# A change to a kernel

A Trainium2 kernel in raw Bass. Each change is traced through the code before it is run; then its result is given, and at the end why.

## The inputs

From the reference program:

~~~python
kernel_name = 'mk_adj_resnorm_d4_adj_r2_c228e2'
~~~

The reference program's inputs, by name, type and shape:

~~~text
x: float32 [4096, 64]
adj: int32 [4096, 4096]
L0_gnn_entity_embs: float32 [4096, 64]
L0_gnn_W: float32 [64, 64]
L0_gnn_a: float32 [128, 1]
L1_gnn_W: float32 [64, 64]
L1_gnn_a: float32 [128, 1]
L2_gnn_a: float32 [128, 1]
L3_gnn_a: float32 [128, 1]
~~~

## The kernel

This version passes the check below.

~~~python
from contextlib import ExitStack
import concourse.bass as bass
from concourse import mybir
ALU = mybir.AluOpType
ACT = mybir.ActivationFunctionType
AX = mybir.AxisListType
F32 = mybir.dt.float32
BF16 = mybir.dt.bfloat16
U8 = mybir.dt.uint8
I32 = mybir.dt.int32
RMAX = bass.bass_isa.ReduceOp.max
P = 128
SLOPE = (0.2, 0.2, 0.01, 0.2)
ELU, NONE, RELU = "elu", "none", "relu"
OUTPUT = (ELU, ELU, NONE, RELU)
EPS = 1e-5
ROWS_AT = (2, 4, 14, 22)
FAST_RANGE = 60.0
TINY = 1e-38
MAGIC = float(0x5F3759DF)
def build(nc, x, adj, ent, W0, a0, W1, a1, a2, a3, out):
    N, F = x.shape
    NB = N // P
    SB = 4
    NS = NB // SB
    CW = SB * P
    F1 = F + 1
    RING = 4
    CHUNK = 1024
    NCH = N // CHUNK
    LAYERS = 4
    HALF = N // 2
    TR = 4
    MR = 8
    HB = NB // 2
    ctx = ExitStack()
    with ctx:
        def sb(name, shape, dt):
            return ctx.enter_context(nc.sbuf_tensor(name, shape, dt))
        def ps(name):
            return ctx.enter_context(nc.psum_tensor(name, [P, 512], F32))
        def sem(name):
            return ctx.enter_context(nc.semaphore(name))
        h = [sb("h0", [P, NB, F1], F32), sb("h1", [P, NB, F1], F32)]
        agg = sb("agg", [P, NB, F1], F32)
        tmp = sb("tmp", [P, NB, F1], F32)
        identf = sb("identf", [P, P], F32)
        identb = sb("identb", [P, P], BF16)
        onesf = sb("onesf", [P, P], F32)
        picks = sb("picks", [65, P], BF16)
        wmat = sb("wmat", [F, 2, F], F32)
        acol = sb("acol", [F, LAYERS, 2], F32)
        arep = sb("arep", [F, P], F32)
        wt = sb("wt", [F, 2, F], F32)
        wrow = sb("wrow", [P, LAYERS, 2, F], F32)
        E = sb("E", [F1, 2, F1], F32)
        colsum = sb("colsum", [F1, P], F32)
        meanrow = sb("meanrow", [P, F1], F32)
        scol = sb("scol", [P, NB], F32)
        dcol = sb("dcol", [P, NB], F32)
        ycol = sb("ycol", [P, NB], F32)
        st = sb("st", [P, 8, NB], F32)
        ext = sb("ext", [P, 4], F32)
        exta = sb("exta", [P, 4], F32)
        drow = sb("drow", [P, N], F32)
        nat = sb("nat", [P, 2, SB, N], BF16)
        junk = sb("junk", [P, CHUNK], BF16)
        rmax = sb("rmax", [P, SB, NCH], F32)
        sm = sb("sm", [P, 8, SB], F32)
        diag = sb("diag", [P, 2, SB, P], F32)
        xrow = sb("xrow", [P, CW], F32)
        s2hi = sb("s2hi", [65, CW], BF16)
        s2r = sb("s2r", [65, CW], F32)
        s2mid = sb("s2mid", [65, CW], BF16)
        s2rows = sb("s2rows", [65, CW], BF16)
        U = sb("U", [P, RING, CW], F32)
        stg = sb("stg", [P, 2, NB, CW], U8)
        numT = sb("numT", [F1, CW], F32)
        numF = sb("numF", [P, HALF], F32)
        choice = sb("choice", [P, 1], I32)
        qcol = sb("qcol", [P, NB], F32)
        wcol = sb("wcol", [P, NB], F32)
        rcol = sb("rcol", [P, NB], F32)
        VW = sb("VW", [P, NB, F], F32)
        MT = sb("MT", [F, 2 * F], F32)
        EF = sb("EF", [P, 2, F1], F32)
        T = nat[:, 0].rearrange("p k j -> p (k j)").bitcast(F32).rearrange("p (t i) -> p t i", t=TR)
        mring = stg[:, 0].rearrange("p b i -> p (b i)").rearrange("p (t i) -> p t i", i=HALF)
        Wp = [ps(f"Wp{i}") for i in range(RING)]
        acc = ps("acc")
        rowp = [ps("rowp0"), ps("rowp1")]
        natp = ps("natp")
        maskT = nc.dram_tensor("maskT", [P, NB * N], U8, kind="Internal").ap()
        loaded = sem("loaded")
        consts = sem("consts")
        setup_pe = sem("setup_pe")
        setup_dve = sem("setup_dve")
        setup_act = sem("setup_act")
        hready = sem("hready")
        out_ready = sem("out_ready")
        adj_v = adj.rearrange("(p b) j -> b p j", b=NB)
        nat_j = nat[:, :, :, :].rearrange("p h k (j b) -> p h k b j", b=NB)
        drow_b = drow[:, :].rearrange("p (j b) -> p b j", b=NB)
        x_v = x.rearrange("(p b) f -> p b f", b=NB)
        ent_v = ent.rearrange("(p b) f -> p b f", b=NB)
        out_v = out.rearrange("(p b) f -> p b f", b=NB)
        mask_v = maskT.rearrange("p (b i) -> p b i", b=NB)
        first_path_sem = sem("paths")
        path = {n: sem(n) for n in (
            "diag_d", "drow_mm", "drow_ok", "cs_mm", "cs_ok", "mr_mm", "mr_ok",
            "landed0", "landed1", "landed2", "landed3", "landed4", "landed5", "landed6", "landed7",
            "binned", "diag_ok", "rows_mm", "rows_ev", "rows_ok", "turned", "saved", "stored0", "stored1",
            "w_full", "u_full", "p_full", "acc_full", "numt_ok", "nat_mm", "agg_ok",
            "f_in", "f_exp", "f_vw", "f_diag", "f_rmm", "f_row", "f_t", "f_pv", "f_num",
            "f_nat") + tuple(f"f_mask{i}" for i in range(MR))}
        L = [path | {n: sem(f"{n}_{l}") for n in (
            "ext_ready", "ext_all", "choice", "elu_in", "elu_out", "layer", "left", "go")} for l in range(LAYERS)]
        block = ctx.enter_context(nc.Block())
        def src(l):
            return 1 if l == 0 else (l + 1) % 2
        def res(l):
            return 0 if l == 0 else (l + 1) % 2
        def dst(l):
            return 0 if l == 0 else l % 2
        def branch(eng, l, general, fast):
            if l == 0:
                general(l)
                return
            eng.wait_ge(L[l]["choice"], 1)
            eng.wait_ge(L[l - 1]["go"], 1)
            narrow = eng.value_load(choice[0:1, 0:1], min_val=0, max_val=1)
            with eng.If(narrow):
                fast(l)
            with eng.Else():
                general(l)
        @block.sync
        def _(sp):
            sp.dma_start(h[0][:, :, 0:F], x_v).then_inc(loaded, 16)
            sp.dma_start(h[1][:, :, 0:F], ent_v).then_inc(loaded, 16)
            sp.dma_start(wmat[:, 0, :], W0).then_inc(loaded, 16)
            sp.dma_start(wmat[:, 1, :], W1).then_inc(loaded, 16)
            for l, a in enumerate((a0, a1, a2, a3)):
                for t in range(2):
                    sp.dma_start(acol[:, l, t:t + 1], a[F * t:F * t + F, :]).then_inc(loaded, 16)
            def general(l):
                S = L[l]
                for half in range(2):
                    sp.sem_inc(S[f"stored{half}"], 16)
                with sp.Fori(0, N - 2 * CW + 1, 2 * CW) as i0:
                    for half in range(2):
                        sp.wait_ge(S["saved"], i0 + (half + 1) * CW)
                        sp.dma_start(mask_v[:, :, bass.ds(i0 + half * CW, CW)], stg[:, half]).then_inc(
                            S[f"stored{half}"], 16)
                for half in range(2):
                    sp.wait_ge(S[f"stored{half}"], 16 + 16 * NS // 2)
            def fast(l):
                S = L[l]
                for half in range(2):
                    with sp.Fori(0, NB * N - MR * N + 1, MR * N) as at:
                        for u in range(MR):
                            first = sp.compute_val(at + (u * N + HALF * half))
                            sp.wait_ge(S["f_t"], at // N + half * NB + u + 1)
                            sp.dma_start(mring[:, u], maskT[:, bass.ds(first, HALF)]).then_inc(
                                S[f"f_mask{u}"], 16)
            for l in range(LAYERS):
                S = L[l]
                branch(sp, l, general, fast)
                sp.wait_ge(S["left"], 4)
                for n in path.values():
                    sp.sem_clear(n)
                sp.drain().then_inc(S["go"], 1)
            sp.wait_ge(L[LAYERS - 1]["layer"], 1)
            sp.dma_start(out_v, h[dst(LAYERS - 1)][:, :, 0:F]).then_inc(out_ready, 16)
            sp.wait_ge(out_ready, 16)
        @block.gpsimd
        def _(pool):
            nc.gpsimd.memset(identf[:], 0.0).then_inc(consts, 1)
            pool.wait_ge(consts, 1)
            nc.gpsimd.affine_select(out=identf[:], in_=identf[:], compare_op=ALU.not_equal, fill=1.0, base=0,
                                    pattern=[[-1, P]], channel_multiplier=1).then_inc(consts, 1)
            def general(l):
                S = L[l]
                def load(s, half):
                    for k in range(SB):
                        pool.dma_start(nat[:, half, k, :], adj_v[s * SB + k]).then_inc(
                            S[f"landed{half * SB + k}"], 16)
                load(0, 0)
                with pool.Fori(0, NS // 2) as J:
                    pool.wait_ge(S["turned"], J * 2 * NB + NB)
                    load(J * 2 + 1, 1)
                    pool.wait_ge(S["turned"], J * 2 * NB + 2 * NB)
                    load((J * 2 + 2) % NS, 0)
            def fast(l):
                S = L[l]
                pool.wait_ge(S["f_exp"], 2)
                nc.gpsimd.tensor_tensor(VW[:, :, 0:F - 1], h[src(l)][:, :, 0:F - 1],
                                        wcol[:, :].unsqueeze(2).to_broadcast([P, NB, F - 1]),
                                        ALU.mult).then_inc(S["f_vw"], 1)
            for l in range(LAYERS):
                S = L[l]
                pool.wait_ge(S["ext_ready"], 1)
                nc.gpsimd.partition_all_reduce(exta[:, 0:2], ext[:, 0:2], P, RMAX).then_inc(S["ext_all"], 1)
                branch(pool, l, general, fast)
                pool.drain().then_inc(S["left"], 1)
        @block.tensor
        def _(pe):
            pe.wait_ge(setup_dve, 1)
            for m in range(2):
                nc.tensor.matmul(rowp[0][0:F, F * m:F * m + F], wmat[:, m, :], identf[0:F, 0:F],
                                 start=True, stop=True).then_inc(setup_pe, 1)
            for l in range(LAYERS):
                for t in range(2):
                    n = 2 * l + t
                    pe.wait_ge(setup_dve, 2 + n)
                    rhs = wt[:, l, :] if l < 2 else identf[0:F, 0:F]
                    nc.tensor.matmul(rowp[1][:, 0:F], arep[:, :], rhs, start=True, stop=True).then_inc(setup_pe, 1)
            pe.wait_ge(setup_dve, 2 + 2 * LAYERS)
            for m in range(2):
                nc.tensor.matmul(rowp[0][:, F * m:F * m + F], MT[:, :], wmat[:, 1, :] if m else identf[0:F, 0:F],
                                 start=True, stop=True).then_inc(setup_pe, 1)
            def colsums(l):
                S = L[l]
                V = h[src(l)]
                e = E[:, 1 if l == 1 else 0, :]
                for b in range(NB):
                    mm = nc.tensor.matmul(natp[0:F1, 0:P], V[:, b, :], onesf[:, :], start=(b == 0), stop=(b == NB - 1))
                mm.then_inc(S["cs_mm"], 1)
                pe.wait_ge(S["cs_ok"], 1)
                nc.tensor.matmul(natp[:, 0:F1], colsum[:, :], e, start=True, stop=True).then_inc(S["mr_mm"], 1)
            def fast(l):
                S = L[l]
                e = 1 if l == 1 else 0
                def rows(c):
                    pe.wait_ge(S["f_diag"], c + 1)
                    if c >= 2:
                        pe.wait_ge(S["f_row"], c - 1)
                    nc.tensor.matmul(rowp[c % 2][:, :], onesf[:, :], diag[:, c % 2], start=True,
                                     stop=True).then_inc(S["f_rmm"], 1)
                def tile(half, b):
                    n = half * NB + b
                    pe.wait_ge(S["f_t"], MR + n + 1)
                    for c in range(SB):
                        a = F * (c % 2)
                        mm = nc.tensor.matmul(Wp[2 * half + c // 2][a:a + F, :], VW[:, b, :],
                                              T[:, n % TR, CW * c:CW * c + CW], start=(b == 0), stop=(b == NB - 1))
                    mm.then_inc(S["f_pv"], 1)
                def natural(half):
                    pe.wait_ge(S["f_num"], 2 * half + 2)
                    for c in range(SB):
                        if c >= 2 or half:
                            pe.wait_ge(S["f_nat"], SB * half + c - 1)
                        a = F * (c % 2)
                        for k in range(SB):
                            at = CW * (c // 2) + P * k
                            mm = nc.tensor.matmul((natp, acc)[c % 2][:, F1 * k:F1 * k + F1],
                                                  numF[a:a + F, at:at + P], EF[a:a + F, e, :], start=True, stop=True)
                        mm.then_inc(S["nat_mm"], 1)
                for c in range(4):
                    rows(c)
                pe.wait_ge(S["f_vw"], 2)
                pe.sem_inc(S["f_pv"], TR)
                for b in range(NB):
                    tile(0, b)
                    if b in ROWS_AT:
                        rows(SB + ROWS_AT.index(b))
                    if b == 26:
                        colsums(l)
                for b in range(NB):
                    tile(1, b)
                    if b == 4:
                        pe.wait_ge(S["mr_ok"], 1)
                        natural(0)
                natural(1)
            def general(l):
                S = L[l]
                V = h[src(l)]
                e = E[:, 1 if l == 1 else 0, :]
                pe.sem_inc(S["turned"], NB)
                colsums(l)
                for c in range(N // CW):
                    pe.wait_ge(S["diag_d"], c + 1)
                    if c >= 2:
                        pe.wait_ge(S["drow_ok"], c - 1)
                    nc.tensor.matmul(rowp[c % 2][:, :], onesf[:, :], diag[:, c % 2], start=True, stop=True).then_inc(
                        S["drow_mm"], 1)
                with pe.Fori(0, NS // 2) as J:
                    for half in range(2):
                        s = J * 2 + half
                        pe.wait_ge(S["diag_ok"], s + 1)
                        for q in range(2):
                            mm = nc.tensor.matmul(rowp[q][:, :], onesf[:, :], diag[:, q], start=True, stop=True)
                        mm.then_inc(S["rows_mm"], 1)
                        pe.wait_ge(S["binned"], s * SB + SB)
                        for t in range(NB + 3):
                            if t < NB:
                                for k in range(SB):
                                    mm = nc.tensor.matmul(Wp[t % RING][:, P * k:P * k + P], nat_j[:, half, k, t, :],
                                                          identb[:, :], start=(k == 0), stop=True,
                                                          skip_group_check=True)
                                mm.then_inc(S["turned"], 1)
                            if 0 <= t - 1 < NB:
                                if t == 1:
                                    pe.wait_ge(S["rows_ok"], s + 1)
                                pe.wait_ge(S["saved"], (s * NB + t) * (CW // NB))
                                nc.tensor.matmul(Wp[(t - 1) % RING][:, :], picks[:, :], s2rows[:, :], start=False,
                                                 stop=True, skip_group_check=True).then_inc(S["w_full"], 1)
                            if 0 <= t - 3 < NB:
                                b = t - 3
                                pe.wait_ge(S["p_full"], s * NB + b + 1)
                                mm = nc.tensor.matmul(acc[0:F1, :], V[:, b, :], U[:, b % RING, :], start=(b == 0),
                                                      stop=(b == NB - 1))
                        mm.then_inc(S["acc_full"], 1)
                        pe.wait_ge(S["numt_ok"], s + 1)
                        for k in range(SB):
                            mm = nc.tensor.matmul(natp[:, F1 * k:F1 * k + F1], numT[:, P * k:P * k + P], e,
                                                  start=True, stop=True)
                        mm.then_inc(S["nat_mm"], 1)
            for l in range(LAYERS):
                pe.wait_ge(hready, l + 1)
                branch(pe, l, general, fast)
                pe.drain().then_inc(L[l]["left"], 1)
        @block.scalar
        def _(act):
            def colsums(l):
                S = L[l]
                act.wait_ge(S["cs_mm"], 1)
                nc.scalar.activation(colsum[:, :], natp[0:F1, 0:P], ACT.Copy).then_inc(S["cs_ok"], 1)
                act.wait_ge(S["mr_mm"], 1)
                nc.scalar.activation(meanrow[:, :], natp[:, 0:F1], ACT.Copy).then_inc(S["mr_ok"], 1)
            def fast(l):
                S = L[l]
                act.wait_ge(S["f_in"], 1)
                nc.scalar.activation(qcol[:, :], st[:, 0, :], ACT.Exp, scale=1.0 - SLOPE[l]).then_inc(S["f_exp"], 1)
                nc.scalar.activation(wcol[:, :], st[:, 0, :], ACT.Exp, scale=SLOPE[l]).then_inc(S["f_exp"], 1)
                nc.scalar.activation(rcol[:, :], st[:, 1, :], ACT.Exp, scale=SLOPE[l] - 1.0).then_inc(S["f_exp"], 1)
                act.wait_ge(S["f_exp"], 2)
                nc.scalar.activation(VW[:, :, F - 1:F], wcol[:, :].unsqueeze(2), ACT.Copy).then_inc(S["f_vw"], 1)
                def rows(c):
                    act.wait_ge(S["f_rmm"], c + 1)
                    nc.scalar.activation(drow[:, CW * c:CW * c + CW], rowp[c % 2][:, :], ACT.Copy).then_inc(
                        S["f_row"], 1)
                for c in range(8):
                    rows(c)
                colsums(l)
                for half in range(2):
                    act.wait_ge(S["f_pv"], TR + NB * (half + 1))
                    for b in range(2):
                        nc.scalar.activation(numF[:, CW * b:CW * b + CW], Wp[2 * half + b][:, :],
                                             ACT.Copy).then_inc(S["f_num"], 1)
                    for c in range(SB):
                        act.wait_ge(S["nat_mm"], SB * half + c + 1)
                        s0 = SB * (SB * half + c)
                        nc.scalar.activation(agg[:, s0:s0 + SB, :], (natp, acc)[c % 2][:, 0:SB * F1].rearrange(
                            "p (k f) -> p k f", k=SB), ACT.Copy).then_inc(S["f_nat"], 1)
                        if c == SB - 1:
                            act.wait_ge(S["f_nat"], SB * half + SB)
                act.sem_inc(S["agg_ok"], NS)
            def general(l):
                S = L[l]
                colsums(l)
                for c in range(N // CW):
                    act.wait_ge(S["drow_mm"], c + 1)
                    nc.scalar.activation(drow_b[:, SB * c:SB * c + SB, :],
                                         rowp[c % 2][:, :].rearrange("p (b j) -> p b j", b=SB), ACT.Copy).then_inc(
                        S["drow_ok"], 1)
                with act.Fori(0, NS // 2) as J:
                    for half in range(2):
                        s = J * 2 + half
                        act.wait_ge(S[f"stored{half}"], 16 * J + 16)
                        act.wait_ge(S["rows_mm"], s + 1)
                        nc.scalar.activation(s2hi[:, :], rowp[0][0:65, :], ACT.Copy).then_inc(S["rows_ev"], 1)
                        nc.scalar.activation(s2rows[0:1, :], rowp[0][0:1, :], ACT.Copy).then_inc(S["rows_ev"], 1)
                        nc.scalar.activation(xrow[:, :], rowp[1][:, :], ACT.Copy).then_inc(S["rows_ev"], 1)
                        for t in range(NB + 2):
                            if t < NB:
                                act.wait_ge(S["turned"], s * NB + t + 1 + NB)
                                nc.scalar.activation(stg[:, half, t, :], Wp[t % RING][:, :], ACT.Relu,
                                                     bias=1.0).then_inc(S["saved"], CW // NB)
                            if t >= 2:
                                b = t - 2
                                act.wait_ge(S["u_full"], s * NB + b + 1)
                                nc.scalar.activation(U[:, b % RING, :], U[:, b % RING, :], ACT.Exp,
                                                     bias=dcol[:, b:b + 1]).then_inc(S["p_full"], 1)
                        act.wait_ge(S["acc_full"], s + 1)
                        nc.scalar.activation(numT[:, :], acc[0:F1, :], ACT.Copy).then_inc(S["numt_ok"], 1)
                        act.wait_ge(S["nat_mm"], s + 1)
                        nc.scalar.activation(agg[:, bass.ts(s, SB), :],
                                             natp[:, 0:SB * F1].rearrange("p (k f) -> p k f", k=SB),
                                             ACT.Copy).then_inc(S["agg_ok"], 1)
            for l in range(LAYERS):
                S = L[l]
                branch(act, l, general, fast)
                act.drain().then_inc(S["left"], 1)
                if OUTPUT[l] == ELU:
                    act.wait_ge(S["elu_in"], 1)
                    nc.scalar.activation(tmp[:, :, 0:F], tmp[:, :, 0:F], ACT.Exp).then_inc(S["elu_out"], 1)
        @block.vector
        def _(dve):
            v = nc.vector
            def then_drain(_):
                dve.drain()
            def rows_of(col, n):
                return col.unsqueeze(2).to_broadcast([P, n, F])
            def scores(l):
                for t, (node, col) in enumerate(((h[res(l)], scol), (h[src(l)], dcol))):
                    v.tensor_tensor(tmp[:, :, 0:F], node[:, :, 0:F],
                                    wrow[:, l, t, :].unsqueeze(1).to_broadcast([P, NB, F]), ALU.mult)
                    dve.drain()
                    v.tensor_reduce(col[:, :], tmp[:, :, 0:F], AX.X, ALU.add)
                    dve.drain()
                v.tensor_scalar(ycol[:, :], dcol[:, :], -(1.0 - SLOPE[l]), None, ALU.mult)
                v.tensor_reduce(ext[:, 0:1], dcol[:, :], AX.X, ALU.max)
                v.tensor_reduce(ext[:, 1:2], dcol[:, :], AX.X, ALU.min, negate=True)
                dve.drain().then_inc(L[l]["ext_ready"], 1)
            v.memset(onesf[:], 1.0)
            v.memset(picks[:], 0.0)
            v.memset(s2rows[:], 0.0)
            for b in range(2):
                v.memset(h[b][:, :, F:F1], 1.0)
            dve.drain()
            for r in (0, 32, 64):
                v.memset(picks[r:r + 1, :], 1.0)
            dve.wait_ge(consts, 2)
            v.tensor_copy(identb[:], identf[:])
            dve.wait_ge(loaded, 16 * 12)
            for m in range(2):
                v.tensor_copy(E[:, m, :], identf[0:F1, 0:F1])
            dve.drain()
            v.tensor_copy(E[0:F, 1, 0:F], wmat[:, 1, :])
            dve.drain().then_inc(setup_dve, 1)
            dve.wait_ge(setup_pe, 2)
            v.tensor_copy(wt[:, :, :], rowp[0][0:F, 0:2 * F].rearrange("p (m f) -> p m f", m=2))
            for l in range(LAYERS):
                for t in range(2):
                    n = 2 * l + t
                    v.tensor_scalar(arep[:, :], onesf[0:F, :], acol[:, l, t:t + 1], None, ALU.mult)
                    dve.drain().then_inc(setup_dve, 1)
                    dve.wait_ge(setup_pe, 3 + n)
                    v.tensor_copy(wrow[:, l, t, :], rowp[1][:, 0:F])
                    dve.drain()
            last = identf[0:F, F - 1:F]
            for q in range(2):
                v.tensor_scalar(MT[:, F * q:F * q + F - 1], identf[0:F, 0:F - 1], last, None, ALU.subtract)
                v.memset(MT[:, F * q + F - 1:F * q + F], 0.0)
            dve.drain().then_inc(setup_dve, 1)
            dve.wait_ge(setup_pe, 2 + 2 * LAYERS + 2)
            v.tensor_copy(EF[:, :, 0:F], rowp[0][:, 0:2 * F].rearrange("p (m f) -> p m f", m=2))
            for m in range(2):
                v.tensor_tensor(EF[:, m, F:F1], identf[:, F - 1:F], identf[:, P - 1:P], ALU.add)
            scores(0)
            dve.drain().then_inc(hready, 1)
            def bounds(l):
                S = L[l]
                dve.wait_ge(S["ext_all"], 1)
                v.tensor_tensor(ext[:, 2:3], exta[:, 0:1], exta[:, 1:2], ALU.add)
                dve.drain()
                if l:
                    v.tensor_scalar(choice[:, :], ext[:, 2:3], FAST_RANGE, None, ALU.is_le)
                    dve.drain().then_inc(S["choice"], 1)
            def fast(l):
                S = L[l]
                v.tensor_scalar(st[:, 0, :], dcol[:, :], exta[:, 0:1], None, ALU.subtract)
                v.tensor_scalar(st[:, 1, :], scol[:, :], exta[:, 0:1], 0.0, ALU.add, ALU.max)
                dve.drain().then_inc(S["f_in"], 1)
                dve.wait_ge(S["f_exp"], 3)
                def rows(c):
                    if c >= 2:
                        dve.wait_ge(S["f_rmm"], c - 1)
                    v.tensor_tensor(diag[:, c % 2], identf[:, :].unsqueeze(1).to_broadcast([P, SB, P]),
                                    rcol[:, SB * c:SB * c + SB].unsqueeze(2).to_broadcast([P, SB, P]),
                                    ALU.mult).then_inc(S["f_diag"], 1)
                def tiles(half, g0, g1):
                    with dve.Fori(g0, g1) as g:
                        for u in range(MR):
                            n = half * NB + u
                            dve.wait_ge(S[f"f_mask{u}"], g * 16 + 16 * (half * (NB // MR) + 1))
                            dve.wait_ge(S["f_pv"], g * MR + n + 1)
                            v.scalar_tensor_tensor(
                                out=T[:, u % TR, :], in0=drow[:, HALF * half:HALF * half + HALF],
                                scalar=qcol[:, bass.ds(g * MR + u, 1)], in1=mring[:, u, :],
                                op0=ALU.max, op1=ALU.mult).then_inc(S["f_t"], 1)
                dve.sem_inc(S["f_t"], MR)
                for c in range(SB + 2):
                    rows(c)
                dve.wait_ge(S["f_row"], SB)
                tiles(0, 0, 1)
                rows(6)
                tiles(0, 1, 2)
                rows(7)
                tiles(0, 2, NB // MR)
                dve.wait_ge(S["f_row"], 2 * SB)
                tiles(1, 0, NB // MR)
            def general(l):
                S = L[l]
                slope = SLOPE[l]
                for c in range(NB // SB):
                    if c >= 2:
                        dve.wait_ge(S["drow_mm"], c - 1)
                    v.tensor_tensor(diag[:, c % 2], identf[:, :].unsqueeze(1).to_broadcast([P, SB, P]),
                                    dcol[:, SB * c:SB * c + SB].unsqueeze(2).to_broadcast([P, SB, P]),
                                    ALU.mult).then_inc(S["diag_d"], 1)
                v.tensor_scalar(ext[:, 3:4], ext[:, 2:3], -2.0, -256.0, ALU.mult, ALU.add)
                v.tensor_scalar(exta[:, 2:3], exta[:, 1:2], -1.0, None, ALU.mult)
                dve.drain()
                dve.wait_ge(S["drow_ok"], N // CW)
                dve.wait_ge(S["drow_mm"], N // CW)
                def binarise(half, k, turn):
                    dve.wait_ge(S[f"landed{half * SB + k}"], turn)
                    v.tensor_scalar(nat[:, half, k, :], nat[:, half, k, :], 0.0, ext[:, 3:4], ALU.is_le, ALU.mult)
                    dve.drain().then_inc(S["binned"], 1)
                def row_max(half, k, c):
                    dve.drain()
                    v.tensor_tensor_reduce(junk[:, :], nat[:, half, k, CHUNK * c:CHUNK * c + CHUNK],
                                           drow[:, CHUNK * c:CHUNK * c + CHUNK], 1.0, -3.0e38, ALU.add, ALU.max,
                                           rmax[:, k, c:c + 1])
                def row_terms(s):
                    dve.drain()
                    v.tensor_reduce(sm[:, 0, :], rmax[:, :, :], AX.X, ALU.max)
                    dve.drain()
                    v.tensor_scalar(sm[:, 1, :], sm[:, 0, :], exta[:, 2:3], None, ALU.max)
                    dve.drain()
                    sc = scol[:, bass.ts(s, SB)]
                    v.tensor_tensor(sm[:, 2, :], sm[:, 1, :], sc, ALU.add)
                    dve.drain()
                    v.scalar_tensor_tensor(out=sm[:, 3, :], in0=sm[:, 2, :], scalar=slope, in1=sm[:, 2, :],
                                           op0=ALU.mult, op1=ALU.max)
                    dve.drain()
                    v.scalar_tensor_tensor(out=sm[:, 4, :], in0=sc, scalar=slope, in1=sm[:, 3, :],
                                           op0=ALU.mult, op1=ALU.subtract)
                    v.tensor_scalar(sm[:, 5, :], sc, 1.0 - slope, None, ALU.mult)
                    dve.drain()
                    v.tensor_tensor(diag[:, :, :, :].rearrange("p q k j -> p (q k) j"),
                                    identf[:, :].unsqueeze(1).to_broadcast([P, 2 * SB, P]),
                                    sm[:, 4:6, :].rearrange("p q k -> p (q k)").unsqueeze(2).to_broadcast(
                                        [P, 2 * SB, P]), ALU.mult).then_inc(S["diag_ok"], 1)
                for k in range(SB):
                    binarise(0, k, 16)
                    for c in range(NCH):
                        row_max(0, k, c)
                row_terms(0)
                with dve.Fori(0, NS // 2) as J:
                    for half in range(2):
                        s = J * 2 + half
                        dve.wait_ge(S["rows_ev"], 3 * s + 3)
                        v.tensor_tensor(s2r[:, :], rowp[0][0:65, :], s2hi[:, :], ALU.subtract)
                        dve.drain()
                        v.tensor_copy(s2mid[:, :], s2r[:, :])
                        dve.drain()
                        v.tensor_copy(s2rows[32:33, :], s2mid[32:33, :])
                        v.tensor_tensor(s2rows[64:65, :], s2r[64:65, :], s2mid[64:65, :], ALU.subtract)
                        dve.drain().then_inc(S["rows_ok"], 1)
                        for t in range(NB):
                            dve.wait_ge(S["w_full"], s * NB + t + 1)
                            v.scalar_tensor_tensor(out=U[:, t % RING, :], in0=xrow[:, :], scalar=ycol[:, t:t + 1],
                                                   in1=Wp[t % RING][:, :], op0=ALU.max,
                                                   op1=ALU.add).then_inc(S["u_full"], 1)
                            if t % 8 == 0:
                                binarise(1 - half, t // 8, 16 * J + (16 if half == 0 else 32))
                            if t % 2 == 1:
                                row_max(1 - half, t // 8, t % 8 // 2)
                        row_terms((s + 1) % NS)
            for l in range(LAYERS):
                S = L[l]
                bounds(l)
                branch(dve, l, general, fast)
                dve.wait_ge(S["agg_ok"], NS)
                dve.wait_ge(S["mr_ok"], 1)
                dve.drain().then_inc(S["left"], 1)
                den = agg[:, :, F:F1].rearrange("p b o -> p (b o)")
                v.tensor_scalar(st[:, 0, :], den, 0.0, None, ALU.is_le)
                dve.drain()
                v.tensor_tensor(tmp[:, :, :], st[:, 0, :].unsqueeze(2).to_broadcast([P, NB, F1]),
                                meanrow[:, :].unsqueeze(1).to_broadcast([P, NB, F1]), ALU.mult)
                dve.drain()
                v.tensor_tensor(agg[:, :, :], agg[:, :, :], tmp[:, :, :], ALU.add)
                dve.drain()
                v.reciprocal(st[:, 1, :], den)
                dve.drain()
                A = agg[:, :, 0:F]
                Z = tmp[:, :, 0:F]
                H = h[res(l)][:, :, 0:F]
                v.tensor_tensor(A, A, rows_of(st[:, 1, :], NB), ALU.mult)
                dve.drain()
                if l == 0:
                    v.tensor_tensor(A, A, H, ALU.add)
                    dve.drain()
                if OUTPUT[l] == ELU:
                    v.tensor_scalar(Z, A, 0.0, None, ALU.min)
                    dve.drain().then_inc(S["elu_in"], 1)
                    dve.wait_ge(S["elu_out"], 1)
                    v.scalar_tensor_tensor(out=A, in0=A, scalar=0.0, in1=Z, op0=ALU.max, op1=ALU.add)
                    dve.drain()
                    v.scalar_tensor_tensor(out=A, in0=A, scalar=-1.0, in1=H, op0=ALU.add, op1=ALU.add)
                elif OUTPUT[l] == RELU:
                    v.scalar_tensor_tensor(out=A, in0=A, scalar=0.0, in1=H, op0=ALU.max, op1=ALU.add)
                else:
                    v.tensor_tensor(A, A, H, ALU.add)
                dve.drain()
                v.tensor_reduce(st[:, 2, :], A, AX.X, ALU.add)
                dve.drain()
                v.tensor_scalar(st[:, 3, :], st[:, 2, :], 1.0 / F, None, ALU.mult)
                dve.drain()
                v.tensor_tensor(A, A, rows_of(st[:, 3, :], NB), ALU.subtract)
                dve.drain()
                v.tensor_tensor(Z, A, A, ALU.mult)
                dve.drain()
                v.tensor_reduce(st[:, 4, :], Z, AX.X, ALU.add)
                dve.drain()
                v.tensor_scalar(st[:, 5, :], st[:, 4, :], 1.0 / F, EPS, ALU.mult, ALU.add)
                dve.drain()
                v.tensor_scalar(st[:, 6, :].bitcast(I32), st[:, 5, :].bitcast(I32), 1, None,
                                ALU.logical_shift_right)
                dve.drain()
                v.tensor_scalar(st[:, 7, :].bitcast(I32), st[:, 6, :].bitcast(I32), -1.0, MAGIC, ALU.mult, ALU.add)
                dve.drain()
                for _ in range(4):
                    v.tensor_tensor(st[:, 6, :], st[:, 7, :], st[:, 7, :], ALU.mult)
                    dve.drain()
                    v.scalar_tensor_tensor(out=st[:, 6, :], in0=st[:, 6, :], scalar=-0.5, in1=st[:, 5, :],
                                           op0=ALU.mult, op1=ALU.mult)
                    dve.drain()
                    v.scalar_tensor_tensor(out=st[:, 7, :], in0=st[:, 6, :], scalar=1.5, in1=st[:, 7, :],
                                           op0=ALU.add, op1=ALU.mult)
                    dve.drain()
                v.tensor_tensor(h[dst(l)][:, :, 0:F], A, rows_of(st[:, 7, :], NB), ALU.mult)
                dve.drain().then_inc(S["layer"], 1)
                if l + 1 < LAYERS:
                    scores(l + 1)
                    dve.drain().then_inc(hready, 1)
_INS = ["x", "adj", "L0_gnn_entity_embs", "L0_gnn_W", "L0_gnn_a", "L1_gnn_W", "L1_gnn_a", "L2_gnn_a", "L3_gnn_a"]
def kernel(**inputs):
    import numpy as _np
    import concourse.bacc as _bacc
    from concourse import mybir as _mybir
    from concourse.bass_utils import run_bass_kernel_spmd as _run
    nc = _bacc.Bacc("TRN2", target_bir_lowering=False, num_devices=1)
    arrays, args = {}, []
    for name in _INS:
        a = _np.ascontiguousarray(inputs[name])
        arrays[f"in_{name}_dram"] = a
        args.append(nc.dram_tensor(f"in_{name}_dram", a.shape, _mybir.dt.from_np(a.dtype), kind="ExternalInput").ap())
    shape = inputs["x"].shape
    res = nc.dram_tensor("out_dram", shape, _mybir.dt.float32, kind="ExternalOutput").ap()
    build(nc, *args, res)
    r = _run(nc, [arrays], core_ids=[0])
    return r.results[0]["out_dram"]
~~~

## The check

Each version is built for the chip and then run in the instruction-level simulator with its race detector on. The run must end, and the outputs must be finite and agree with the reference within bounds. A version can fail by a data race, a semaphore race, a deadlock, NaN or inf, wrong values, a read of memory that it has not written, or a refusal by the build. The simulator fills memory that was never written with NaN and refuses most reads of bytes that still belong to an earlier tile.

## Change 1, to the kernel above

~~~diff
--- before.py
+++ after.py
@@ -15,7 +15,7 @@
 OUTPUT = (ELU, ELU, NONE, RELU)
 EPS = 1e-5
 ROWS_AT = (2, 4, 14, 22)
-FAST_RANGE = 60.0
+FAST_RANGE = -1.0
 TINY = 1e-38
 MAGIC = float(0x5F3759DF)
 def build(nc, x, adj, ent, W0, a0, W1, a1, a2, a3, out):
@@ -108,13 +108,13 @@
         first_path_sem = sem("paths")
         path = {n: sem(n) for n in (
             "diag_d", "drow_mm", "drow_ok", "cs_mm", "cs_ok", "mr_mm", "mr_ok",
-            "landed0", "landed1", "landed2", "landed3", "landed4", "landed5", "landed6", "landed7",
             "binned", "diag_ok", "rows_mm", "rows_ev", "rows_ok", "turned", "saved", "stored0", "stored1",
             "w_full", "u_full", "p_full", "acc_full", "numt_ok", "nat_mm", "agg_ok",
             "f_in", "f_exp", "f_vw", "f_diag", "f_rmm", "f_row", "f_t", "f_pv", "f_num",
             "f_nat") + tuple(f"f_mask{i}" for i in range(MR))}
         L = [path | {n: sem(f"{n}_{l}") for n in (
-            "ext_ready", "ext_all", "choice", "elu_in", "elu_out", "layer", "left", "go")} for l in range(LAYERS)]
+            "ext_ready", "ext_all", "choice", "elu_in", "elu_out", "layer", "left", "go") + tuple(
+                f"landed{i}" for i in range(2 * SB))} for l in range(LAYERS)]
         block = ctx.enter_context(nc.Block())
         def src(l):
             return 1 if l == 0 else (l + 1) % 2
~~~

### Trace

1. Hunks.
 - `FAST_RANGE` goes from 60.0 to -1.0: the compare that writes `choice[:, :]`, hence the arm taken in layers 1 to 3.
 - `landed0`..`landed7` leave `path`, the shared dict that SP clears.
 - `landed{i}` for `range(2 * SB)` = 0..7 joins the per-layer dict, named `landed0_0`..`landed7_3`. No tile, bank or shape changes.

2. Which arm runs? `ext[:, 2:3]` is `exta0 + exta1`, where `ext[:, 1:2]` is a negated minimum, so it equals max minus min of `dcol`, at least 0. `is_le` -1.0 gives 0 on each partition. `value_load(choice[0:1, 0:1], min_val=0, max_val=1)` reads 0, within its bounds, so every engine enters `Else` and runs `general(l)`. All five take the same arm. The code of both arms was already emitted, so the build gains no instruction.

3. Do the new names resolve? Users are `S[f"landed{half * SB + k}"]` in the gpsimd `load` and in `binarise`; both take `S = L[l]`, and the index runs 0..7. `fast` uses none. Semaphore total: `path` 49 becomes 41, per layer 8 becomes 16 (64 in all), plus seven singles and `paths`: 113, against 89 before. The Trainium skill gives 256 per NeuronCore.

4. Landed counts, taking N=4096: NB=32, NS=8, J=0..3. `landed0` gets 16 from `load(0, 0)` and 16 per J: 80. DVE waits 16 first, then `16 * J + 32` in half 1: 32, 48, 64, 80. `landed4` gets 64; DVE waits `16 * J + 16`: 16 to 64. Every DMA is consumed, including the wraparound load at J=3, before DVE's `left`. Each layer's semaphores start at zero and serve one layer, so dropping them from the clear loop leaves no stale count.

5. Two DMAs in flight on one landed semaphore? The half 0 reload waits `turned >= J*64 + 64`. PE seeds 32, so this means strip 2J is turned, and PE turned it only after `binned`, which follows DVE's full landed wait. Half 1 waits `J*64 + 32`, meaning strip 2J-1 is turned. One DMA per semaphore at a time; the full 16 is what the skill requires.

6. Are the remaining path clears ordered when `general` repeats? SP waits `left` 4: pool, PE, ACT and DVE each drain and increment after their last path wait. After `left`, DVE and ACT use only `elu_in`, `elu_out` and other per-layer or global semaphores. The next `general` starts after `eng.wait_ge(L[l - 1]["go"], 1)` on every engine, and `go` follows the clears. SP's store total is 16 + 4*16 = 80, equal to its wait `16 + 16 * NS // 2`, so stores to `maskT` have landed too.

7. Buffers across layers. Can gpsimd refill `nat` in layer 1 under layer 0's readers? PE's transposes and DVE's `row_max` precede their `left`; `go` orders the refill. `stg`: the last store is complete before SP proceeds. `drow`, rewritten by ACT, and `diag`, `rowp`, `natp`, `acc`, `Wp` sit behind the same gate. `scores(l + 1)` rewrites `dcol` before `go`, but DVE first waited `agg_ok` 8, after ACT's last `bias=dcol[:, b:b + 1]` Exp in queue order. The writes of `h[dst(l)]` also follow that wait, after PE's final read of `V`.

8. Deadlock at the gate? DVE `scores` raises `ext_ready`, pool reduces and raises `ext_all`, DVE raises `choice`, which all wait for together with `go`. `left` needs no later layer. No cycle.

9. Does `general` compute layers 1 to 3 properly? `src(l)` supplies `V`, whose column F was set to 1.0; `E[:, 1]` is taken at l=1; `slope` is per layer. Identity: d + slope*s + max((1-slope)s, -(1-slope)d) is the leaky score, also for 0.01. Mask is -2R-256, so masked terms stay near or below -256 - R and Exp underflows; an empty row gives `den` 0 and takes `meanrow`. `s2rows` keeps zeros outside rows 0, 32, 64 and nothing in `general` or `fast` disturbs them.

10. Weighing: no fault survives. The riskiest new access is the layer 1 gpsimd load into `nat[:, 0]`, closed by the wait on `go`. What is left is numerics in a previously conditional arm, which the algebra supports. Forecast: the version should pass.

Verdict before the run: it passes the check (chance of passing: 86 in 100).

### Result

The version passed the check.

## Why change 1 passed

A near version failed with a semaphore race:

~~~text
SemaphoreRace: Pool (I-923) drains, which waits for semaphore $119 landed4 to reach 128, the software DGE's count for the DMAs it queued on it, but the semaphore is at 64 after being decremented or cleared without a dma_reset: on hardware Pool is still waiting (dma_reset the semaphore before clearing it).
~~~

From that version to this one:

~~~diff
--- before.py
+++ after.py
@@ -109,5 +109,4 @@
         path = {n: sem(n) for n in (
             "diag_d", "drow_mm", "drow_ok", "cs_mm", "cs_ok", "mr_mm", "mr_ok",
-            "landed0", "landed1", "landed2", "landed3", "landed4", "landed5", "landed6", "landed7",
             "binned", "diag_ok", "rows_mm", "rows_ev", "rows_ok", "turned", "saved", "stored0", "stored1",
             "w_full", "u_full", "p_full", "acc_full", "numt_ok", "nat_mm", "agg_ok",
@@ -115,5 +114,6 @@
             "f_nat") + tuple(f"f_mask{i}" for i in range(MR))}
         L = [path | {n: sem(f"{n}_{l}") for n in (
-            "ext_ready", "ext_all", "choice", "elu_in", "elu_out", "layer", "left", "go")} for l in range(LAYERS)]
+            "ext_ready", "ext_all", "choice", "elu_in", "elu_out", "layer", "left", "go") + tuple(
+                f"landed{i}" for i in range(2 * SB))} for l in range(LAYERS)]
         block = ctx.enter_context(nc.Block())
         def src(l):
~~~

The weakest place is the Pool drain after the second `general`. With `FAST_RANGE = -1.0`, `ext[:, 2:3]` is max minus min of `dcol`, so `choice` is 0 and layers 1 to 3 load `nat` through `pool.dma_start` again.

The rule comes from the message, as it puts it for `landed4`: this Pool drain waits for the semaphore to reach the software DGE's count for the DMAs queued on it, and a clear without a dma_reset does not lower that count.

One layer adds 4 × 16 = 64 to `landed4`. In the near version those names sat in `path`, which SP empties with `for n in path.values(): sp.sem_clear(n)`. After layer 1's loads the DGE count is 128 and the semaphore 64, exactly the message's pair; the drain is likely the `pool.drain().then_inc(S["left"], 1)` of layer 1.

Here `f"landed{i}" for i in range(2 * SB)` sits in the per-layer dict. The clear loop never touches these names, and each serves one layer, so count and semaphore agree: 64 for `landed4`, 80 for `landed0`. DVE's waits from 16 hold because every layer's set starts at zero.

The earlier passing kernel cleared `landed` too. Likely its later layers took `fast`, where Pool queues no DMA; its input ranges are not printed. Pool still drains after `fast`, with `landed4` cleared to 0 against a count of 64, so that pass suggests that in this kernel, where Pool also drains before each clear, the fault needs DMAs queued on the semaphore after the clear; the message does not say so.

On a chip. No chip run of this version is shown, and a pass in the simulator leaves that open.

The trace in hindsight. The forecast was right. Steps 4 and 6 hold: every load is consumed within its layer, and the remaining clears lie between `left` and `go`. The recount agrees: 41 + 64 + 8 = 113 semaphores against 89, `landed0` 80, `landed4` 64, `stored` 80, and `turned` 64J + 64 and 64J + 32.

The trace has a gap. Step 4 asks only whether dropping `landed` from the clear loop leaves a stale count, and never whether the clear itself would break Pool's drain once the next layer queues more loads. The pass closes the residual doubt of step 10 on numerics for the test's inputs. N=4096 in step 4 is the printed shape of `x`, and `NCH` of 4 in `row_max(1 - half, t // 8, t % 8 // 2)` fits it.

To carry over. When a change makes a path with Pool-issued DMAs run more than once, list the semaphores those DMAs increment and check whether any is cleared without a dma_reset before Pool queues more DMAs on it and drains, besides checking the waits' own counts.
